# A change to a kernel

A Trainium2 kernel in raw Bass. Each change is traced through the code before it is run; then its result is given, and at the end why.

## The inputs

The reference program's inputs, by name, type and shape:

~~~text
x: float32 [4, 256, 256]
ctx_1024: float32 [4, 256, 128]
g_xattn: float32 [2]
g_ffn: float32 [2]
L0_xattn_Wq: float32 [128, 128]
L0_xattn_bq: float32 [128]
L0_xattn_Wk: float32 [128, 128]
L0_xattn_bk: float32 [128]
L0_ffn_gate_w: float32 [1408, 256]
L0_ffn_down_w: float32 [256, 704]
L0_ffn_gate_norm_w: float32 [256]
L0_ffn_down_norm_w: float32 [704]
L1_xattn_Wq: float32 [256, 2048]
L1_xattn_Wk: float32 [128, 2048]
L1_xattn_Wv: float32 [128, 2048]
L1_xattn_Wo: float32 [2048, 256]
L1_xattn_gq: float32 [128]
L1_xattn_gk: float32 [128]
L1_ffn_gate_w: float32 [64, 256]
L1_ffn_gu_w: float32 [64, 128, 256]
L1_ffn_dp_w: float32 [64, 256, 64]
L1_ffn_sh_gate_w: float32 [64, 256]
L1_ffn_sh_up_w: float32 [64, 256]
L1_ffn_sh_down_w: float32 [256, 64]
L1_ffn_sh_gate1_w: float32 [1, 256]
~~~

## The kernel

This version passes the check below. Parts that the changes do not touch are left out, as marked.

~~~python
from contextlib import ExitStack
import concourse.bass as bass
from concourse import mybir
F32 = mybir.dt.float32
F32R = mybir.dt.float32r
BF16 = mybir.dt.bfloat16
ALU = mybir.AluOpType
ACT = mybir.ActivationFunctionType
AX = mybir.AxisListType
P = 128
BATCH, SEQ, HID, CDIM = 4, 256, 256, 128
TOK = BATCH * SEQ
TILES = TOK // P
KH = HID // P
INTER = 704
HALF = INTER // 2
KI = 6
TAIL = INTER - 5 * P
# ... lines 19 to 25 left out
MAGIC = 12582912.0
# ... lines 27 to 30 left out
def flamingo_kernel(nc, x_tok, ctx_tok, ctxT, qk0, bias0, gains, gate_wT, down_wT, down_tail,
                    norm_g1, norm_g2, gqk, head_qk, head_vo, router_w, expert_w, shared_w,
                    shared_down, outT, w_rows):
    with ExitStack() as ctx:
        def sb(name, shape, dt=F32):
            return ctx.enter_context(nc.sbuf_tensor(name, shape, dt))
        def sem(name):
            return ctx.enter_context(nc.semaphore(name))
        pairs = [ctx.enter_context(nc.psum_tensor(f"bank{2 * i}", [P, 2, 512], F32)) for i in range(4)]
        bank = [pairs[i // 2][:, i % 2, :] for i in range(8)]
        def wait(engine, semaphore, value):
            if not (isinstance(value, int) and value <= 0):
                engine.wait_ge(semaphore, value)
        ident = sb("ident", [P, P])
        ones = sb("ones", [P, P])
        ones_r = sb("ones_r", [P, P], F32R)
        minus_half = sb("minus_half", [P, 8])
        minus_magic = sb("minus_magic", [P, 1])
        x = sb("x", [P, TILES, HID])
        ctxT_hi = sb("ctxT_hi", [P, TOK], F32R)
        ctxT_lo = sb("ctxT_lo", [P, TOK], F32R)
        ctx_hi = sb("ctx_hi", [P, TILES, CDIM], F32R)
        ctx_lo = sb("ctx_lo", [P, TILES, CDIM], F32R)
        gains_raw = sb("gains_raw", [P, 4])
        tg = sb("tg", [P, 4])
        spare = sb("spare", [P, 1])
        stats = sb("stats", [P, TILES, 6])
        mv = sb("mv", [P, TILES, 2])
        vare = sb("vare", [P, TILES])
        rstd = sb("rstd", [P, TILES])
        u = sb("u", [P, TILES, HID])
        xnT_hi = sb("xnT_hi", [P, KH, TOK], F32R)
        xnT_lo = sb("xnT_lo", [P, KH, TOK], F32R)
        bqk = sb("bqk", [P, 2])
# ... lines 65 to 71 stand in the diff
        wsk = sb("wsk", [P, 2])
        sc2 = sb("sc2", [P, TILES])
        negm = sb("negm", [P, TILES])
        sumh = sb("sumh", [P, TILES])
        amax2 = sb("amax2", [P, TILES])
        gqk_raw = sb("gqk_raw", [P, 2])
        gk = sb("gk", [P, 1])
        ssq = sb("ssq", [P, 2, 8])
        msq = sb("msq", [P, 8])
        rk = sb("rk", [P, 4])
        rq = sb("rq", [P, 4, 4])
        rowmax = sb("rowmax", [P, 2, 2, 2])
        shift = sb("shift", [P, 2, 2, 2])
        rowsum = sb("rowsum", [P, 2, 2, 2])
        rowinv = sb("rowinv", [P, 2, 2, 2])
        raw = sb("raw", [P, 2, 768])
        front_hi = sb("front_hi", [P, EARLY, 768], F32R)
        front_lo = sb("front_lo", [P, EARLY, 768], F32R)
        wvo_raw = sb("wvo_raw", [P, 768])
        r_raw = sb("r_raw", [P, KH, LOGC])
        s_raw = sb("s_raw", [P, 2, KH, EI])
        sdn_raw = sb("sdn_raw", [P, HID])
# ... lines 94 to 105 left out
        l_ctxT, l_ctx, l_qk0, l_small = (sem(n) for n in ("l_ctxT", "l_ctx", "l_qk0", "l_small"))
        l_gate, l_down, l_g1, l_g2, l_gqk = (sem(n) for n in ("l_gate", "l_down", "l_g1", "l_g2", "l_gqk"))
        l_router, l_shared = sem("l_router"), sem("l_shared")
        l_hqk = [sem("l_hqk0"), sem("l_hqk1")]
        l_x = [sem("l_x0"), sem("l_x1")]
        l_hvo, l_out = sem("l_hvo"), sem("l_out")
        l_exp = [sem(f"l_exp{i}") for i in range(4)]
        pool_const = sem("pool_const")
        v_const, g_ctx = sem("v_const"), sem("g_ctx")
        a_ctx, a_tg = sem("a_ctx"), sem("a_tg")
        v_link = sem("v_link")
        link_n = [0]
        def link(dve, ins):
            link_n[0] += 1
            ins.then_inc(v_link, 1)
            dve.wait_ge(v_link, link_n[0])
        g_link = sem("g_link")
# ... lines 123 to 127 left out
        v_pw1, v_pw2, v_pw4, v_pw5 = (sem(f"v_pw{i}") for i in (1, 2, 4, 5))
        g_pw1, g_pw2, g_pw3, g_pw4, g_pw5 = (sem(f"g_pw{i}") for i in range(1, 6))
        g_gain, v_sc1, v_sc2, g_sc1, g_sc2 = (sem(n) for n in ("g_gain", "v_sc1", "v_sc2", "g_sc1", "g_sc2"))
        g_u0, t_u0, a_x0 = sem("g_u0"), sem("t_u0"), sem("a_x0")
        a_n, v_u, t_u, a_u, c_u = sem("a_n"), sem("v_u"), sem("t_u"), sem("a_u"), sem("c_u")
        t_qkA, a_qkA, t_eA, v_mA, a_eA, v_nA, t_aA, a_aA, t_oA, v_xA = (sem(n) for n in (
# ... lines 134 to 141 left out
        gate_raw = sf("gate_raw", [P, KH, 2 * INTER])
        down_raw = sf("down_raw", [P, KI, HID])
        wqk0 = sf("wqk0", [P, 2, D])
        sf("beside_first_m", [P, 4 * HID])
        g1 = sf("g1", [P, HID])
        w1 = sf("w1", [P, TILES, HID])
        qT = sf("qT", [P, 2, KH, P], BF16)
        gate_t = sf("gate_t", [P, KH, 2 * INTER], BF16)
        g2 = sf("g2", [P, INTER])
        hs = sf("hs", [P, 4, INTER])
        junk = sf("junk", [P, INTER])
        w2 = sf("w2", [P, TILES, INTER])
        hT = sf("hT", [P, 2, KI, P], BF16)
        down_t = sf("down_t", [P, KI, HID], BF16)
        bctx.close()
        silu_g, h_raw = hs[:, 0:2, :], hs[:, 2:4, :]
        flat = w2[:, :, :].rearrange("p i n -> p (i n)")
        qkA = flat[:, 0:2 * TOK].rearrange("p (i n) -> p i n", i=2)
        attA = flat[:, 2 * TOK:4 * TOK].rearrange("p (b m n) -> p b m n", b=BATCH, m=2)
        attT_A = flat[:, 4 * TOK:5 * TOK].rearrange("p (s j n) -> p s j n", s=2, j=2)
        a_abs, t_abs, a_gw, a_dw = sem("a_abs"), sem("t_abs"), sem("a_gw"), sem("a_dw")
# ... lines 163 to 170 stand in the diff
        k_raw = sc("k_raw", [P, 2, 2, 2, D])
        q_raw = sc("q_raw", [P, 2, 2, 2, D])
        qh, ql = sc("qh", [P, 2, 2, SEQ], F32R), sc("ql", [P, 2, 2, SEQ], F32R)
        kh, kl = sc("kh", [P, 2, 2, SEQ], F32R), sc("kl", [P, 2, 2, SEQ], F32R)
        att = sc("att", [P, 2, 2, 2, SEQ])
        k_sq = sc("k_sq", [P, 2, 2, D])
        m_all = sc("m_all", [P, PAIRS, 2, 2, HID], F32R)
        attT_hi = sc("attT_hi", [P, 2, 2, SEQ], F32R)
        attT_lo = sc("attT_lo", [P, 2, 2, SEQ], F32R)
        o_hi, o_lo = sc("o_hi", [P, 2, SEQ], F32R), sc("o_lo", [P, 2, SEQ], F32R)
        back_hi = sc("back_hi", [P, PAIRS - EARLY, 768], F32R)
        back_lo = sc("back_lo", [P, PAIRS - EARLY, 768], F32R)
        cctx.close()
        m_hi, m_lo = m_all[:, :, 0, :, :], m_all[:, :, 1, :, :]
        t_S, t_T, t_O, t_Y, t_Q, t_K, t_TQ, t_TK, t_M = (sem(n) for n in (
            "t_S", "t_T", "t_O", "t_Y", "t_Q", "t_K", "t_TQ", "t_TK", "t_M"))
        a_exp, a_Thi, a_rawQ, a_sqQ, a_rawK, a_sqK, a_hiQ, a_hiK, a_Ohi, a_Mhi, a_Whi = (sem(n) for n in (
            "a_exp", "a_Thi", "a_rawQ", "a_sqQ", "a_rawK", "a_sqK", "a_hiQ", "a_hiK", "a_Ohi", "a_Mhi", "a_Whi"))
        v_max, v_shift_c, v_Tlo, v_Y, v_inv, v_Qlo, v_Klo, v_sqK, v_mk, v_mq, v_Olo, v_Mlo, v_gk = (
            sem(n) for n in ("v_max", "v_shift_c", "v_Tlo", "v_Y", "v_inv", "v_Qlo", "v_Klo", "v_sqK", "v_mk",
                             "v_mq", "v_Olo", "v_Mlo", "v_gk"))
        g_rk, g_rq, g_kn, g_att, v_Wlo, g_Wlo = (sem(n) for n in ("g_rk", "g_rq", "g_kn", "g_att", "v_Wlo", "g_Wlo"))
# ... lines 193 to 200 left out
        sdn_hi, sdn_lo = sd("sdn_hi", [P, HID], F32R), sd("sdn_lo", [P, HID], F32R)
        xT_end = sd("xT_end", [P, KH, TOK])
        final = sd("final", [P, 2, 2, 512])
        x_blocks = sd("x_blocks", [P, TILES, HID])
# ... lines 205 to 208 left out
        a_att, t_log, v_log, v_shift, a_wexp, v_wt, v_xT, l_xT, g_rw, a_rw, g_Elo = (sem(n) for n in (
            "a_att", "t_log", "v_log", "v_shift", "a_wexp", "v_wt", "v_xT", "l_xT", "g_rw", "a_rw", "g_Elo"))
        t_wk, a_wk, g_sg, l_wrows = sem("t_wk"), sem("a_wk"), sem("g_sg"), sem("l_wrows")
        l_wall = [sem(f"l_wall{i}") for i in range(4)]
        t_G, t_U, t_SU, t_W, t_D, t_F, a_silu, a_Ihi, a_Ehi, v_mul1, v_mul2, v_Ilo, v_Elo, v_out = (sem(n) for n in (
# ... lines 214 to 222 left out
        def bank4(i):
            return bank[i][:, :].rearrange("p (a n) -> p a n", a=2)
# ... lines 225 to 232 left out
        def split_mm(pe, out, l_hi, l_lo, r_hi_, r_lo_, start, stop):
            pe.matmul(out, l_hi, r_hi_, start=start, stop=False, skip_group_check=True)
            pe.matmul(out, l_hi, r_lo_, start=False, stop=False, skip_group_check=True)
            return pe.matmul(out, l_lo, r_hi_, start=False, stop=stop, skip_group_check=True)
        @block.sync
        def _(sp):
# ... lines 239 to 244 left out
            sp.dma_start(gate_raw[:, :, :], gate_wT).then_inc(l_gate, 16)
            sp.dma_start(g1[:, :], norm_g1.partition_broadcast(P)).then_inc(l_g1, 16)
            sp.dma_start(down_raw[:, 0:5, :], down_wT).then_inc(l_down, 16)
            sp.dma_start(down_raw[0:TAIL, 5, :], down_tail).then_inc(l_down, 16)
# ... lines 249 to 354 left out
        def _(pool):
            pool.memset(ident[:, :], 0.0).then_inc(pool_const, 1)
            pool.memset(ones[:, :], 1.0).then_inc(pool_const, 1)
            pool.memset(minus_half[:, :], -0.5).then_inc(pool_const, 1)
            pool.memset(minus_magic[:, :], -MAGIC).then_inc(pool_const, 1)
            pool.wait_ge(pool_const, 4)
            pool.affine_select(out=ident[:, :], in_=ident[:, :], compare_op=ALU.not_equal, fill=1.0, base=0,
                               pattern=[[-1, P]], channel_multiplier=1).then_inc(pool_const, 1)
            def power(asked, k, src, dst, n, done):
                pool.wait_ge(asked, k + 1)
                pool.tensor_tensor(dst, src, minus_half[:, 0:n], ALU.pow).then_inc(done, 1)
            def both_w(p):
                pool.wait_ge(l_hqk[p % 2], (p // 2) * 16 + 16)
                link_g(pool, pool.tensor_scalar(w_hi(p), raw[:, p % 2, :], 1.0, 0.0, ALU.mult, ALU.add))
# ... lines 369 to 374 left out
            def root_0(b):
                c = slice(2 * b, 2 * b + 2)
                pool.wait_ge(v_pw1, b + 1)
                pool.tensor_scalar(negm[:, c], mv[:, c, 0], -1.0, 0.0, ALU.mult, ALU.add)
                link_g(pool, pool.tensor_scalar(vare[:, c], mv[:, c, 1], 1.0, EPS, ALU.mult, ALU.add))
                pool.tensor_tensor(rstd[:, c], vare[:, c], minus_half[:, 0:2], ALU.pow).then_inc(g_pw1, 1)
            def root_1(b):
                c = slice(2 * b, 2 * b + 2)
                pool.wait_ge(v_pw2, b + 1)
                link_g(pool, pool.tensor_scalar(tinyB[:, 0, c], mv[:, c, 1], 1.0 + EPS, EPS * EPS, ALU.mult, ALU.add))
                pool.tensor_tensor(tinyB[:, 1, c], tinyB[:, 0, c], minus_half[:, 0:2], ALU.pow).then_inc(g_pw2, 1)
            def root_2(b):
                c = slice(2 * b, 2 * b + 2)
                pool.wait_ge(a_h1, 2 * b + 2)
                link_g(pool, pool.tensor_scalar(tinyB[:, 5, c], sumh[:, c], 1.0 / INTER, EPS, ALU.mult, ALU.add))
                pool.tensor_tensor(tinyB[:, 6, c], tinyB[:, 5, c], minus_half[:, 0:2], ALU.pow).then_inc(g_pw3, 1)
            def root_3(b):
                c = slice(2 * b, 2 * b + 2)
                pool.wait_ge(v_pw4, b + 1)
                pool.tensor_scalar(negm[:, c], mv[:, c, 0], -1.0, 0.0, ALU.mult, ALU.add)
                link_g(pool, pool.tensor_scalar(vare[:, c], mv[:, c, 1], 1.0, EPS, ALU.mult, ALU.add))
                link_g(pool, pool.tensor_tensor(rstd[:, c], vare[:, c], minus_half[:, 0:2], ALU.pow))
                pool.tensor_tensor(negm[:, c], negm[:, c], rstd[:, c], ALU.mult).then_inc(g_pw4, 1)
            def scale_gain(gain, loaded):
                pool.wait_ge(loaded, 16)
                pool.tensor_scalar(gain[:, :], gain[:, :], GAIN, 0.0, ALU.mult, ALU.add).then_inc(g_gain, 1)
            def scale_back_1(b):
                c = slice(2 * b, 2 * b + 2)
                pool.wait_ge(v_sc1, b + 1)
                if b == 0:
                    pool.wait_ge(v_abs, 1)
                    pool.tensor_scalar(wsk[:, 0:1], wsc[:, 0:1], 1.0 / (127.0 * GAIN), 0.0, ALU.mult, ALU.add)
# ... lines 407 to 409 left out
            def scale_back_2(b):
                c = slice(2 * b, 2 * b + 2)
                pool.wait_ge(v_sc2, b + 1)
                if b == 0:
                    pool.wait_ge(v_abs, 2)
# ... lines 415 to 419 left out
            def normalise_0(b):
                pool.wait_ge(g_pw1, b + 1)
                for i in range(2 * b, 2 * b + 2):
                    pool.tensor_scalar(u[:, i, :], x[:, i, :], negm[:, i:i + 1], rstd[:, i:i + 1], ALU.add,
                                       ALU.mult).then_inc(g_u0, 1)
            def round_gate(k):
                pool.wait_ge(v_wsi, 1)
                pool.tensor_scalar(gate_raw[:, k, :], gate_raw[:, k, :], wsi[:, 0:1], MAGIC, ALU.mult,
                                   ALU.add).then_inc(g_gr, 1)
            def times_gain(i):
                pool.wait_ge(v_h1, i + 1)
                pool.tensor_tensor(w2[:, i, :], h_raw[:, i % 2, :], g2[:, :], ALU.mult).then_inc(g_w2, 1)
            def rms_k(n):
                pool.wait_ge(v_mk, n + 1)
                wait(pool, g_kn, n)
                pool.tensor_tensor(rk[:, :], msq[:, 4:8], minus_half[:, 0:4], ALU.pow).then_inc(g_rk, 1)
                pool.wait_ge(g_rk, n + 1)
                k = k_raw[:, n % 2, :, :, :].rearrange("p t h d -> p (t h) d")
                pool.tensor_tensor(k, k, rk[:, :].unsqueeze(2).broadcast_to([P, 4, D]),
                                   ALU.mult).then_inc(g_kn, 1)
            def rms_q(n):
                wait(pool, a_exp, n * 4 - 12)
                pool.wait_ge(v_mq, n + 1)
                pool.tensor_tensor(rq[:, n % 4, :], msq[:, 0:4], minus_half[:, 0:4], ALU.pow).then_inc(g_rq, 1)
            def normalise_att(n, h):
                pool.wait_ge(v_inv, n * 2 + h + 1)
                a = att[:, n % 2, h, :, :]
# ... lines 447 to 452 stand in the diff
            normalise_0(0)
            root_0(1)
            root_0(2)
            normalise_0(1)
            normalise_0(2)
            scale_gain(g1, l_g1)
            root_0(3)
            normalise_0(3)
            round_gate(0)
            root_1(0)
            scale_gain(g2, l_g2)
            round_gate(1)
            scale_back_1(0)
            root_1(1)
            root_1(2)
            scale_back_1(1)
            pool.wait_ge(g_gain, 2)
            times_gain(0)
            rms_k(0)
            times_gain(1)
            scale_back_1(2)
# ... lines 474 to 503 left out
            def shared_gate(half):
                pool.wait_ge(a_wexp, 2 * half + 2)
                wait(pool, t_wk, half)
                link_g(pool, pool.tensor_scalar(shg[:, :], shg[:, :], 0.5, 0.5, ALU.mult, ALU.add))
                link_g(pool, pool.tensor_scalar(shcat[:, :, 0].bitcast(F32R), shg[:, :], 1.0, 0.0, ALU.mult, ALU.add))
# ... lines 509 to 564 left out
        def _(pe):
# ... lines 566 to 584 left out
            def query_key(i, h, bk):
                pe.matmul(bank[bk][:, :], wqk0[:, i, :], ctxT_raw[:, h * 512:(h + 1) * 512],
                          start=True, stop=True).then_inc(t_qkA, 1)
            def energy(b, bk):
                for m in range(2):
                    c = b * SEQ + m * P
                    mm = pe.matmul(bank4(bk)[:, m, :], qkA[:, 0, c:c + P], qkA[:, 1, b * SEQ:(b + 1) * SEQ],
                                   start=True, stop=True)
                mm.then_inc(t_eA, 1)
            def turn_att(b, bk):
                pe.wait_ge(v_nA, b + 1)
                for j in range(2):
                    for m in range(2):
                        mm = pe.transpose(bank4(bk)[:, j, m * P:(m + 1) * P],
                                          attA[:, b, m, j * P:(j + 1) * P], ident[:, :])
                mm.then_inc(t_aA, 1)
            def mix(b, bk):
                pe.wait_ge(a_aA, b + 1)
                pe.wait_ge(a_x0, b + 1)
                for t in range(2):
                    for j in range(2):
                        c = (2 * b + t) * P
# ... lines 607 to 617 stand in the diff
                    mm = pe.transpose(bank[bk][:, k * P:(k + 1) * P], w1[:, i, k * P:(k + 1) * P], ident[:, :])
                mm.then_inc(t_q1, 1)
            def half_up(i, c0, done):
                for c in (c0, c0 + 1):
                    for k in range(KH):
                        mm = pe.matmul(bank[c][:, 0:HALF], qT[:, i % 2, k, :],
                                       gate_t[:, k, c * HALF:(c + 1) * HALF], start=k == 0, stop=k == KH - 1)
                mm.then_inc(done, 1)
            def gate_0(i):
                pe.wait_ge(a_q1, i + 1)
                wait(pe, a_s1, i)
                half_up(i, 0, t_y1)
            def up_0(i):
                wait(pe, v_h1, i)
                half_up(i, 2, t_z1)
            def turn_q2(i, bk, bk2):
                pe.wait_ge(v_r2, i + 1)
                for k in range(KI):
                    n = P if k < 5 else TAIL
                    to, c = (bk, k) if k < 4 else (bk2, k - 4)
                    mm = pe.transpose(bank[to][0:n, c * P:(c + 1) * P], w2[:, i, k * P:k * P + n], ident[:, :])
                mm.then_inc(t_q2, 1)
            def down(i, bk2):
                pe.wait_ge(a_q2, i + 1)
                for k in range(KI):
                    n = P if k < 5 else TAIL
                    mm = pe.matmul(bank[bk2][:, HID:2 * HID], hT[0:n, i % 2, k, :], down_t[0:n, k, :],
                                   start=k == 0, stop=k == KI - 1)
# ... lines 646 to 733 left out
            def keep_busy(bk, times):
                for _ in range(times):
                    pe.matmul(bank[bk][:, :], ones_r[:, :], ctxT_hi[:, 0:512], start=True, stop=True)
# ... lines 737 to 742 left out
            def router(half, j, bk):
                pe.wait_ge(g_rw, 2)
                pe.wait_ge(c_u, 4 + 2 * half + 2)
                for i in range(2):
                    c = (half * 4 + 2 * j + i) * P
                    for k in range(KH):
                        both = r_both[:, k * 2 * LOGC:k * 2 * LOGC + 256]
                        pe.matmul(bank4(bk)[:, i, :], xnT_hi[:, k, c:c + P], both, start=k == 0, stop=False,
                                  skip_group_check=True)
                        mm = pe.matmul(bank4(bk)[:, i, :], xnT_lo[:, k, c:c + P], both, start=False,
                                       stop=k == KH - 1, skip_group_check=True)
                mm.then_inc(t_log, 1)
            def turn_weights(half, bk):
                pe.wait_ge(g_sg, 2 + half)
                wait(pe, v_wt, 3 * half)
                for i in range(4):
                    mm = pe.transpose(bank[bk][0:EXPERTS + 2, i * P:(i + 1) * P], chosen_all[:, i, :], ident[:, :])
# ... lines 760 to 766 left out
            def gate_mm(par, t, bk, part, done):
                for k in range(KH):
                    c = part * 256 + k * P
                    mm = split_mm(pe, bank[bk][:, :], e_hi[:, par, c:c + P], e_lo[:, par, c:c + P],
# ... lines 771 to 773 left out
            def experts_down(par, slot, t, s, start=False):
                pe.wait_ge(v_Ilo, s + 1)
                for hb in range(2):
                    c = 512 + hb * P
                    mm = split_mm(pe, bank[ACC[hb][t]][:, :], e_hi[:, par, c:c + P], e_lo[:, par, c:c + P],
                                  inter_hi[:, slot, :], inter_lo[:, slot, :], start, False)
                mm.then_inc(t_D, 1)
            pe.wait_ge(pool_const, 2)
            for _ in range(8):
                pe.matmul(bank[4][:, 0:P], ones[:, :], ones[:, :], start=True, stop=True)
            pe.wait_ge(l_ctxT, 16)
            pe.wait_ge(l_qk0, 16)
            query_key(0, 0, 4)
            query_key(1, 0, 5)
            pe.wait_ge(a_qkA, 1)
            query_key(0, 1, 4)
            pe.wait_ge(a_qkA, 2)
            energy(0, 5)
            query_key(1, 1, 6)
            pe.wait_ge(a_qkA, 3)
            energy(1, 4)
            pe.wait_ge(pool_const, 5)
            turn_rows_0(0, 7)
            pe.wait_ge(a_qkA, 4)
            energy(2, 5)
            turn_att(0, 6)
            pe.wait_ge(a_x0, 1)
            energy(3, 7)
            mix(0, 4)
            pe.wait_ge(a_eA, 6)
            turn_att(1, 5)
            turn_rows_0(1, 6)
# ... lines 806 to 820 stand in the diff
            pe.wait_ge(v_xA, 2)
            keep_busy(6, 4)
            mix(2, 6)
            turn_q1(0, 3)
            turn_q1(1, 2)
            keep_busy(1, 10)
            pe.wait_ge(a_gw, 2)
            gate_0(0)
            pe.wait_ge(a_q1, 2)
            up_0(0)
            pe.wait_ge(a_x0, 4)
            keep_busy(4, 2)
            proj_k(0, 4, True)
            gate_0(1)
            turn_q1(2, 6)
            turn_q1(3, 7)
            pe.wait_ge(v_Mlo, 1)
            proj_k(1, 5, True)
            up_0(1)
            pe.wait_ge(a_sqK, 4)
            fuse_vo(1, 4)
# ... lines 842 to 1001 left out
            def shared_up(t, bk):
                for k in range(KH):
                    mm = split_mm(pe, bank[bk][:, :], s_hi[:, k, :, :], s_lo[:, k, :, :],
# ... lines 1005 to 1007 left out
            def shared_gain(t):
                pe.matmul(bank[2 + t][:, :], ones_r[EXPERTS:EXPERTS + 2, :],
                          shT[EXPERTS:EXPERTS + 2, t * 512:(t + 1) * 512], start=True,
                          stop=True).then_inc(t_W, 1)
            def shared_down_mm(slot, t, s, start):
                pe.wait_ge(v_Ilo, s + 1)
                for hb in range(2):
                    c = slice(hb * P, (hb + 1) * P)
                    pe.matmul(bank[ACC[hb][t]][:, :], sdn_hi[:, c], inter_hi[:, slot, :], start=start, stop=False,
                              skip_group_check=True)
                    mm = pe.matmul(bank[ACC[hb][t]][:, :], sdn_lo[:, c], inter_hi[:, slot, :], start=False,
                                   stop=t == 0, skip_group_check=True)
# ... lines 1020 to 1049 left out
            def last_up(cols, bk, part, done):
                for k in range(KH):
                    c = part * 256 + k * P
                    mm = split_mm(pe, bank[bk][:, 0:256], e_hi[:, 3, c:c + P], e_lo[:, 3, c:c + P],
                                  xnT_hi[:, k, cols], xnT_lo[:, k, cols], k == 0, k == KH - 1)
                mm.then_inc(done, 1)
            def last_down(half, s):
                pe.wait_ge(v_Ilo, s + 1)
                cols = slice(half * 256, (half + 1) * 256)
                for hb in range(2):
                    c = 512 + hb * P
                    mm = split_mm(pe, bank[ACC[hb][1]][:, cols], e_hi[:, 3, c:c + P], e_lo[:, 3, c:c + P],
# ... lines 1062 to 1075 left out
        def _(act):
# ... lines 1077 to 1082 left out
            def copy_qk(i, h, k, bk):
                act.wait_ge(t_qkA, k + 1)
                act.activation(qkA[:, i, h * 512:(h + 1) * 512], bank[bk][:, :], ACT.Identity,
                               bias=bqk[:, i:i + 1]).then_inc(a_qkA, 1)
            def exp_A(b, bk):
                act.wait_ge(v_mA, b + 1)
                for m in range(2):
                    act.activation(attA[:, b, m, :], bank4(bk)[:, m, :], ACT.Exp, bias=nmA[:, b, m:m + 1],
                                   accum_out=sumA[:, b, m:m + 1]).then_inc(a_eA, 1)
            def copy_att(b, bk):
                act.wait_ge(t_aA, b + 1)
                wait(act, t_oA, b - 1)
                act.activation(attT_A[:, b % 2, :, :], bank4(bk), ACT.Copy).then_inc(a_aA, 1)
            def split_w(p):
                act.wait_ge(l_hqk[p % 2], (p // 2) * 16 + 16)
                act.activation(w_hi(p), raw[:, p % 2, :], ACT.Copy).then_inc(a_Whi, 1)
            def square_k(n, bk):
                act.wait_ge(a_rawK, n + 1)
                for c in range(4):
                    sq = bank[bk][:, c * D:(c + 1) * D]
                    act.activation(sq, sq, ACT.Square,
                                   accum_out=ssq[:, n % 2, 4 + c:5 + c]).then_inc(a_sqK, 1)
            def copy_q1(i, bk):
                act.wait_ge(t_q1, i + 1)
# ... lines 1107 to 1112 stand in the diff
                wait(act, v_h1, i - 1)
                act.activation(silu_g[:, i % 2, :].rearrange("p (c n) -> p c n", c=2), pairs[0][:, :, 0:HALF],
                               ACT.Silu, scale=tinyB[:, 4, i:i + 1]).then_inc(a_s1, 1)
            def square_h(i):
                act.wait_ge(v_h1, i + 1)
                wait(act, a_h1, i)
                act.activation(junk[:, :], h_raw[:, i % 2, :], ACT.Square, accum_out=sumh[:, i:i + 1]).then_inc(a_h1, 1)
            def copy_q2(i, bk, bk2):
                act.wait_ge(t_q2, i + 1)
                wait(act, t_y2, i - 1)
                act.activation(hT[:, i % 2, 0:4, :].rearrange("p k n -> p (k n)"), bank[bk][:, :],
                               ACT.Identity, bias=minus_magic[:, 0:1])
                act.activation(hT[:, i % 2, 4:6, :].rearrange("p k n -> p (k n)"), bank[bk2][:, 0:2 * P],
                               ACT.Identity, bias=minus_magic[:, 0:1]).then_inc(a_q2, 1)
            def normalise_1(b):
                act.wait_ge(g_pw4, b + 1)
                for i in range(2 * b, 2 * b + 2):
                    act.activation(u[:, i, :], x[:, i, :], ACT.Identity, scale=rstd[:, i:i + 1],
                                   bias=negm[:, i:i + 1]).then_inc(a_n, 1)
            def raw_q(n, bk=QBK):
                act.wait_ge(t_Q, n + 1)
                wait(act, t_TQ, n - 1)
                act.activation(q_raw[:, n % 2, :, :, :].rearrange("p t h d -> p (t h d)"), bank[bk][:, :],
                               ACT.Copy).then_inc(a_rawQ, 1)
            def square_q(n, bk=QBK):
                act.wait_ge(a_rawQ, n + 1)
                wait(act, v_mq, n - 1)
                for c in range(4):
                    sq = bank[bk][:, c * D:(c + 1) * D]
                    act.activation(sq, sq, ACT.Square,
                                   accum_out=ssq[:, n % 2, c:c + 1]).then_inc(a_sqQ, 1)
            def raw_k(n, bk=KBK):
                act.wait_ge(t_K, n + 1)
                wait(act, t_TK, n - 1)
                act.activation(k_raw[:, n % 2, :, :, :].rearrange("p t h d -> p (t h d)"), bank[bk][:, :],
# ... lines 1148 to 1152 left out
            def high_k(n, bk=KBK):
                act.wait_ge(t_TK, n + 1)
                wait(act, t_S, n * 2 - 2)
                act.activation(kh[:, :, n % 2, :], bank4(bk), ACT.Copy, scale=gk[:, 0:1]).then_inc(a_hiK, 1)
            def exps(n, h):
                act.wait_ge(v_shift_c, n + 1)
                wait(act, t_T, n * 2 - 2)
                for t in range(2):
                    act.activation(att[:, n % 2, h, t, :], bank4(SBK[h])[:, t, :], ACT.Exp,
                                   bias=shift[:, n % 2, h, t:t + 1], scale=rq[:, n % 4, t * 2 + h:t * 2 + h + 1],
                                   accum_out=rowsum[:, n % 2, h, t:t + 1]).then_inc(a_exp, 1)
            def normalise_att(n):
                act.wait_ge(v_inv, n * 2 + 2)
                for t in range(2):
                    a = att[:, n % 2, 1, t, :]
                    act.activation(a, a, ACT.Copy, scale=rowinv[:, n % 2, 1, t:t + 1]).then_inc(a_att, 1)
            def high_m(p, bk=KBK):
                act.wait_ge(t_M, p + 1)
                act.activation(m_hi[:, p, :, :], bank4(bk), ACT.Copy, scale=tg[:, 1:2]).then_inc(a_Mhi, 1)
            def weight_exps(half):
                act.wait_ge(v_shift, half + 1)
                act.activation(wexp[:, :, :], shifted[:, :, :], ACT.Exp).then_inc(a_wexp, 1)
                act.activation(shg[:, :], logits[:, :, EXPERTS], ACT.Tanh, scale=0.5).then_inc(a_wexp, 1)
            def keep_rows(half, bk):
                act.wait_ge(t_wk, half + 1)
                act.activation(w_keep[:, half, :], bank[bk][0:EXPERTS + 2, :], ACT.Copy).then_inc(a_wk, 1)
# ... lines 1179 to 1185 left out
            def silu(slot, s, q):
                act.wait_ge(t_G, q + 1)
                wait(act, v_mul1, s - 1)
                act.activation(gate_s[:, slot, :], bank[GB][:, :], ACT.Silu).then_inc(a_silu, 1)
# ... lines 1190 to 1192 left out
            def silu_shared(slot, s, t, bk):
                act.wait_ge(t_SU, t + 1)
                act.wait_ge(v_mul1, s - 1)
                act.activation(gate_s[EI:P, slot, :], bank[bk][0:EI, :], ACT.Silu).then_inc(a_silu, 1)
            def high_shared(slot, s):
                act.wait_ge(v_mul2, s + 1)
                act.activation(inter_hi[EI:P, slot, :], inter[EI:P, slot, :], ACT.Copy).then_inc(a_Ihi, 1)
            act.wait_ge(l_ctxT, 16)
            act.activation(ctxT_hi[:, :], ctxT_raw[:, :], ACT.Copy).then_inc(a_ctx, 1)
            act.wait_ge(l_small, 32)
            act.activation(tg[:, :], gains_raw[:, :], ACT.Tanh).then_inc(a_tg, 1)
            copy_qk(0, 0, 0, 4)
            copy_qk(1, 0, 1, 5)
            copy_qk(0, 1, 2, 4)
            exp_A(0, 5)
            copy_qk(1, 1, 3, 6)
            copy_rows_0(0, 7)
            exp_A(1, 4)
            copy_att(0, 6)
            exp_A(2, 5)
            act.wait_ge(l_gate, 16)
            act.activation(hs[:, :, :].rearrange("p k n -> p (k n)"),
                           gate_raw[:, :, :].rearrange("p k n -> p (k n)"), ACT.Abs,
                           accum_out=absum[:, 0:1]).then_inc(a_abs, 1)
            copy_att(1, 5)
# ... lines 1218 to 1247 stand in the diff
            raw_k(0, 4)
            copy_q1(2, 6)
            square_k(0, 4)
            raw_k(1, 5)
            silu_0(1)
            square_h(0)
            silu_0(2)
            square_k(1, 5)
# ... lines 1256 to 1265 stand in the diff
            copy_q1(5, 6)
            square_h(2)
            silu_0(4)
            square_h(3)
            copy_q2(0, 5, 6)
            square_h(4)
            copy_q2(1, 3, 2)
            high_m(1, 4)
            silu_0(5)
            copy_q1(6, 3)
            high_m(2, 5)
            split_w(3)
            silu_0(6)
            copy_q2(2, 4, 6)
            copy_q1(7, 1)
            act.wait_ge(v_gk, 1)
            high_k(0, 7)
            square_h(5)
            normalise_1(0)
            silu_0(7)
            raw_k(2, 4)
# ... lines 1287 to 1432 left out
            def last_silu(half, bk, s):
# ... lines 1434 to 1436 left out
                act.activation(gate_s[:, 1, cols], bank[bk][:, 0:256], ACT.Silu).then_inc(a_silu, 1)
# ... lines 1438 to 1447 left out
        def _(dve):
            T = tinyB
            def tile_stats(i0, i1):
                for i in range(i0, i1):
                    ins = dve.bn_stats(stats[:, i, :], x[:, i, :])
                link(dve, ins)
# ... lines 1454 to 1456 left out
            def ask_rstd(i0, i1, asked):
                dve.tensor_scalar(vare[:, i0:i1], mv[:, i0:i1, 1], EPS, None, ALU.add).then_inc(asked, 1)
# ... lines 1459 to 1472 left out
            def norm_A(b):
                dve.wait_ge(a_eA, 2 * b + 2)
                link(dve, dve.reciprocal(invA[:, b, :], sumA[:, b, :]))
# ... lines 1476 to 1479 left out
            def add_A(b, bk):
                dve.wait_ge(t_oA, b + 1)
                xb = x[:, 2 * b:2 * b + 2, :]
                dve.scalar_tensor_tensor(xb, bank4(bk), tg[:, 0:1], xb, ALU.mult, ALU.add).then_inc(v_xA, 1)
# ... lines 1484 to 1487 left out
            def times_g1(b):
                for i in range(2 * b, 2 * b + 2):
                    ins = dve.scalar_tensor_tensor(w1[:, i, :], x[:, i, :], mv[:, i, 0:1], g1[:, :], ALU.subtract,
                                                   ALU.mult)
                link(dve, ins)
            def absmax_1(b):
                c = slice(2 * b, 2 * b + 2)
                link(dve, dve.tensor_reduce(T[:, 3, c], w1[:, c, :], AX.X, ALU.max, apply_absolute_value=True))
                link(dve, dve.reciprocal(T[:, 10, c], T[:, 3, c]))
            def scales_1(b):
                c = slice(2 * b, 2 * b + 2)
                dve.wait_ge(g_pw2, b + 1)
                dve.scalar_tensor_tensor(T[:, 2, c], T[:, 10, c], 127.0, T[:, 1, c], ALU.mult,
                                         ALU.min).then_inc(v_sc1, 1)
                dve.wait_ge(v_sc1, b + 1)
            def round_1(i):
                dve.tensor_scalar(w1[:, i, :], w1[:, i, :], T[:, 2, i:i + 1], MAGIC, ALU.mult,
                                  ALU.add).then_inc(v_r1, 1)
            def weight_scale(i, bk, n):
                dve.wait_ge(t_abs, i + 1)
                dve.tensor_scalar(wsc[:, i:i + 1], bank[bk][:, 0:1], 1.0 / n, EPS, ALU.mult,
                                  ALU.max).then_inc(v_abs, 1)
# ... lines 1510 to 1521 stand in the diff
            def times_up_0(i):
                dve.wait_ge(a_s1, i + 1)
                dve.wait_ge(t_z1, i + 1)
                wait(dve, a_h1, i - 1)
                wait(dve, g_w2, i - 1)
                dve.scalar_tensor_tensor(h_raw[:, i % 2, :].rearrange("p (c n) -> p c n", c=2),
                                         pairs[1][:, :, 0:HALF], T[:, 4, i:i + 1],
                                         silu_g[:, i % 2, :].rearrange("p (c n) -> p c n", c=2), ALU.mult,
                                         ALU.mult).then_inc(v_h1, 1)
            def absmax_2(i):
                dve.wait_ge(g_w2, i + 1)
                dve.tensor_reduce(amax2[:, i:i + 1], w2[:, i, :], AX.X, ALU.max,
                                  apply_absolute_value=True).then_inc(v_amax, 1)
            def scales_2(b):
                c = slice(2 * b, 2 * b + 2)
                dve.wait_ge(v_amax, 2 * b + 2)
                link(dve, dve.reciprocal(T[:, 11, c], amax2[:, c]))
                dve.wait_ge(g_pw3, b + 1)
                dve.scalar_tensor_tensor(sc2[:, c], T[:, 11, c], 127.0, T[:, 6, c], ALU.mult,
                                         ALU.min).then_inc(v_sc2, 1)
                dve.wait_ge(v_sc2, b + 1)
            def round_2(i):
                dve.tensor_scalar(w2[:, i, :], w2[:, i, :], sc2[:, i:i + 1], MAGIC, ALU.mult,
                                  ALU.add).then_inc(v_r2, 1)
            def add_down(i, bk2):
                dve.wait_ge(t_y2, i + 1)
                dve.wait_ge(g_sc2, i // 2 + 1)
                dve.scalar_tensor_tensor(x[:, i, :], bank[bk2][:, HID:2 * HID], T[:, 7, i:i + 1], x[:, i, :],
                                         ALU.mult, ALU.add).then_inc(v_xB, 1)
# ... lines 1551 to 1555 left out
            def first_mean_k(n):
                dve.wait_ge(a_sqK, n * 4 + 4)
                wait(dve, g_rk, n)
                dve.tensor_scalar(msq[:, 4:8], ssq[:, n % 2, 4:8], 1.0 / D, EPS, ALU.mult, ALU.add).then_inc(v_mk, 1)
# ... lines 1560 to 1567 left out
            def mean_k(n):
# ... lines 1569 to 1571 left out
                for c in range(4):
                    k = k_raw[:, n % 2, c // 2, c % 2, :]
                    dve.tensor_tensor_reduce(out=k_sq[:, c // 2, c % 2, :], in0=k, in1=k, scale=1.0, scalar=0.0,
                                             op0=ALU.mult, op1=ALU.add,
                                             accum_out=ssq[:, n % 2, 4 + c:5 + c]).then_inc(v_sqK, 1)
                wait(dve, g_rk, n)
                dve.wait_ge(v_sqK, n * 4 - 4)
                dve.tensor_scalar(msq[:, 4:8], ssq[:, n % 2, 4:8], 1.0 / D, EPS, ALU.mult, ALU.add).then_inc(v_mk, 1)
            def mean_q(n):
                dve.wait_ge(a_sqQ, n * 4 + 4)
                wait(dve, g_rq, n)
                dve.tensor_scalar(msq[:, 0:4], ssq[:, n % 2, 0:4], 1.0 / D, EPS, ALU.mult, ALU.add).then_inc(v_mq, 1)
# ... lines 1584 to 1600 left out
            def add_output(b):
                dve.wait_ge(t_Y, 16 * b + 16)
                xb = x[:, 2 * b:2 * b + 2, :]
                dve.tensor_tensor(xb, bank4(YBK), xb, ALU.add).then_inc(v_Y, 1)
# ... lines 1605 to 1611 left out
            def take_logits(half, j, bk):
# ... lines 1613 to 1615 left out
                link(dve, dve.tensor_copy(logits[:, 2 * j:2 * j + 2, :], bank4(bk)[:, :, 0:LOGC]))
                dve.tensor_tensor(logits[:, 2 * j:2 * j + 2, :], bank4(bk)[:, :, LOGC:2 * LOGC],
                                  logits[:, 2 * j:2 * j + 2, :], ALU.add).then_inc(v_log, 1)
            def best_eight(half):
# ... lines 1620 to 1622 left out
                link(dve, ins)
# ... lines 1624 to 1627 left out
            def choose():
# ... lines 1629 to 1632 left out
                link(dve, ins)
                link(dve, dve.tensor_tensor(chosen[:, :, :], struck[:, :, :], lg, ALU.not_equal))
            def sum_weights(half):
                dve.wait_ge(a_wexp, 2 * half + 2)
                link(dve, dve.tensor_tensor(chosen[:, :, :], chosen[:, :, :], wexp[:, :, :], ALU.mult))
                link(dve, dve.tensor_reduce(wsum[:, :], chosen[:, :, :], AX.X, ALU.add))
# ... lines 1639 to 1647 left out
            def times_up(slot, s, q):
                dve.wait_ge(a_silu, s + 1)
                dve.wait_ge(t_U, q + 1)
                dve.tensor_tensor(prod[:, slot, :], gate_s[:, slot, :], bank[UB][:, :],
                                  ALU.mult).then_inc(v_mul1, 1)
            def shared_times_up(slot, s, bk):
                dve.wait_ge(a_silu, s + 1)
                dve.tensor_tensor(prod[EI:P, slot, :], gate_s[EI:P, slot, :], bank[bk][EI:P, :],
                                  ALU.mult).then_inc(v_mul1, 1)
            def times_shared(slot, s, t):
# ... lines 1658 to 1660 left out
                dve.tensor_tensor(inter[EI:P, slot, :], prod[EI:P, slot, :], bank[2 + t][EI:P, :],
# ... lines 1662 to 1674 left out
                                  ALU.subtract).then_inc(v_Ilo, 1)
            dve.wait_ge(pool_const, 5)
            dve.tensor_copy(ones_r[:, :], ones[:, :]).then_inc(v_const, 1)
            dve.wait_ge(l_x[0], 16)
            stats_0(0)
            stats_0(1)
            dve.wait_ge(l_x[1], 16)
            stats_0(2)
            max_A(0, 5)
            stats_0(3)
            norm_A(0)
            max_A(1, 4)
            max_A(2, 5)
            norm_A(1)
            max_A(3, 7)
            norm_A(2)
            dve.wait_ge(a_tg, 1)
            add_A(0, 4)
            stats_1(0)
            weight_scale(0, 4, 2 * INTER * HID)
            dve.wait_ge(g_gain, 1)
# ... lines 1696 to 1703 stand in the diff
            round_1(0)
# ... lines 1705 to 1712 stand in the diff
            stats_1(2)
            round_1(2)
            low_w(0)
            times_g1(2)
            round_1(3)
            low_w(1)
            low_m(0, 5)
            times_up_0(0)
            absmax_1(2)
            dve.wait_ge(l_gqk, 16)
# ... lines 1723 to 1734 stand in the diff
            times_up_0(2)
            round_1(5)
            absmax_2(1)
            stats_1(3)
            scales_2(0)
            times_up_0(3)
            round_2(0)
            times_g1(3)
            round_2(1)
            times_up_0(4)
            absmax_1(3)
            absmax_2(2)
            scales_1(3)
            absmax_2(3)
            round_1(6)
            add_down(0, 6)
            scales_2(1)
            low_m(1, 4)
            round_2(2)
            round_1(7)
            add_down(1, 2)
# ... lines 1756 to 1810 left out
            for g in range(GROUPS):
# ... lines 1812 to 1842 left out
                if g in (10, 17):
                    dve.wait_ge(v_Y, 1 + g // 17)
                    link(dve, tile_stats(g // 17 * 2, g // 17 * 2 + 2))
# ... lines 1846 to 1883 left out
            def finish(t):
                for hb in range(2):
                    dve.wait_ge(t_F, 4 * t + hb + 1)
                    dve.scalar_tensor_tensor(final[:, hb, t, :], bank[ACC[hb][t]][:, :], tg[:, 3:4],
                                             xT_end[:, hb, t * 512:(t + 1) * 512], ALU.mult, ALU.add).then_inc(v_out, 1)
            for q in range(2, 24):
                products(q, q % 2, q, q, q // 4)
                if q in (2, 3, 4, 5):
                    link(dve, tile_stats(q + 2, q + 3))
# ... lines 1893 to 1949 left out
            def last_up(half, bk, s):
# ... lines 1951 to 1954 left out
                dve.tensor_tensor(inter[:, 1, cols], prod[:, 1, cols], bank[bk][:, 0:256], ALU.mult).then_inc(v_mul2, 1)
# ... lines 1956 to 1967 left out
def kernel(**inputs):
# ... lines 1969 to 1974 left out
    def parts(v):
# ... lines 1976 to 1980 left out
    wo = a["L1_xattn_Wo"].reshape(PAIRS, 2, D, HID).transpose(0, 2, 1, 3).reshape(PAIRS, D, 2 * HID)
    gu = a["L1_ffn_gu_w"].reshape(EPAIRS, 2, 2, EI, KH, P).transpose(0, 5, 2, 4, 1, 3).reshape(EPAIRS, P, 512)
    dp = a["L1_ffn_dp_w"].reshape(EPAIRS, 2, HID, EI).transpose(0, 1, 3, 2).reshape(EPAIRS, P, HID)
    router = np.concatenate([a["L1_ffn_gate_w"], a["L1_ffn_sh_gate1_w"],
                             np.zeros((1, HID), np.float32)], 0).T
    downT = a["L0_ffn_down_w"].T
    arrays = {
        "x_tok": tiles(a["x"].reshape(TOK, HID)),
# ... lines 1989 to 1993 left out
        "gate_wT": parts(a["L0_ffn_gate_w"].T),
        "down_wT": parts(downT[:5 * P]),
# ... lines 1996 to 2001 left out
        "router_w": parts(router),
        "expert_w": np.concatenate([gu, dp], 2),
        "shared_w": np.stack([parts(a["L1_ffn_sh_gate_w"].T), parts(a["L1_ffn_sh_up_w"].T)], 1),
# ... lines 2005 to 2015 left out
    return np.ascontiguousarray(outT.reshape(HID, TOK).T).reshape(BATCH, SEQ, HID)
~~~

## The check

Each version is built for the chip and then run in the instruction-level simulator with its race detector on. The run must end, and the outputs must be finite and agree with the reference within bounds. A version can fail by a data race, a semaphore race, a deadlock, NaN or inf, wrong values, a read of memory that it has not written, or a refusal by the build. The simulator fills memory that was never written with NaN and refuses most reads of bytes that still belong to an earlier tile. The race detector takes semaphore waits and drains, with what follows from them, as order. Queue order serves between TensorE's matmuls and transposes, except in the row-tile case below; on another engine it does not order a compute instruction's write after an earlier compute instruction's read, whatever the distance. It also counts as data races, when nothing orders them, two engines on one PSUM bank and 32-partition quadrant, reads included; two matmuls from different row tiles of one tiling mode into one bank and quadrant; and two Pool instructions in which different Q7 cores both read or both write the same 16 partitions, the cores being counted from each operand's start partition. A wait on an engine's compute instruction covers its earlier compute instructions. Most reads of SBUF or PSUM bytes last written under another tensor's name are refused, padding included.

## Change 1, to the kernel above

~~~diff
--- before.py
+++ after.py
@@ -65,7 +65,7 @@
         nmA = sb("nmA", [P, BATCH, 2])
         sumA = sb("sumA", [P, BATCH, 2])
         invA = sb("invA", [P, BATCH, 2])
-        absum = sb("absum", [P, 3])
+        absum = sb("absum", [P, 2])
         wsc = sb("wsc", [P, 2])
         wsi = sb("wsi", [P, 2])
         tinyB = sb("tinyB", [P, 12, TILES])
@@ -163,8 +163,8 @@
         t_q1, a_q1, t_y1, t_z1, a_s1, v_h1, a_h1 = (sem(n) for n in (
             "t_q1", "a_q1", "t_y1", "t_z1", "a_s1", "v_h1", "a_h1"))
         v_r2, t_q2, a_q2, t_y2, v_xB = (sem(n) for n in ("v_r2", "t_q2", "a_q2", "t_y2", "v_xB"))
-        v_wsi, g_gr, v_gr, v_dr, v_r1, v_amax, g_w2, v_abs = (sem(n) for n in (
-            "v_wsi", "g_gr", "v_gr", "v_dr", "v_r1", "v_amax", "g_w2", "v_abs"))
+        v_wsi, g_gr, v_dr, v_r1, v_amax, g_w2, v_abs = (sem(n) for n in (
+            "v_wsi", "g_gr", "v_dr", "v_r1", "v_amax", "g_w2", "v_abs"))
         cctx = ExitStack()
         def sc(name, shape, dt=F32):
             return cctx.enter_context(nc.sbuf_tensor(name, shape, dt))
@@ -447,6 +447,7 @@
                 pool.tensor_tensor(a, a, rowinv[:, n % 2, h, :].unsqueeze(2).broadcast_to([P, 2, SEQ]),
                                    ALU.mult).then_inc(g_att, 1)
             pool.wait_ge(pool_const, 5)
+            pool.memset(down_raw[TAIL:P, 5, :], 0.0).then_inc(pool_const, 1)
             pool.wait_ge(a_ctx, 1)
             pool.tensor_tensor(ctxT_lo[:, :], ctxT_raw[:, :], f(ctxT_hi[:, :]), ALU.subtract).then_inc(g_ctx, 1)
             root_0(0)
@@ -607,11 +608,8 @@
                         mm = pe.matmul(bank4(bk)[:, t, :], xT[:, j, c:c + P], attT_A[:, b % 2, j, :],
                                        start=j == 0, stop=j == 1)
                 mm.then_inc(t_oA, 1)
-            def sum_abs(parts, bk):
-                for n, (rows, c) in enumerate(parts):
-                    mm = pe.matmul(bank[bk][:, 0:1], ones[0:rows, :], absum[0:rows, c:c + 1],
-                                   start=n == 0, stop=n == len(parts) - 1, skip_group_check=True)
-                mm.then_inc(t_abs, 1)
+            def sum_abs(c, bk):
+                pe.matmul(bank[bk][:, 0:1], ones[:, :], absum[:, c:c + 1], start=True, stop=True).then_inc(t_abs, 1)
             def turn_q1(i, bk):
                 pe.wait_ge(v_r1, i + 1)
                 for k in range(KH):
@@ -806,15 +804,15 @@
             pe.wait_ge(v_xA, 1)
             keep_busy(4, 2)
             pe.wait_ge(a_abs, 1)
-            sum_abs([(P, 0)], 4)
+            sum_abs(0, 4)
             turn_rows_0(2, 3)
             pe.wait_ge(a_aA, 2)
             turn_att(2, 5)
             pe.wait_ge(v_abs, 1)
             turn_rows_0(3, 4)
             mix(1, 6)
-            pe.wait_ge(a_abs, 3)
-            sum_abs([(P, 1), (TAIL, 2)], 7)
+            pe.wait_ge(a_abs, 2)
+            sum_abs(1, 7)
             turn_att(3, 2)
             pe.wait_ge(a_aA, 3)
             fuse_vo(0, 5)
@@ -1107,6 +1105,9 @@
                 wait(act, t_z1, i - 1)
                 act.activation(qT[:, i % 2, :, :].rearrange("p k n -> p (k n)"), bank[bk][:, 0:HID], ACT.Identity,
                                bias=minus_magic[:, 0:1]).then_inc(a_q1, 1)
+            def turn_gate(k):
+                act.wait_ge(g_gr, k + 1)
+                act.activation(gate_t[:, k, :], gate_raw[:, k, :], ACT.Sign, bias=minus_magic[:, 0:1]).then_inc(a_gw, 1)
             def silu_0(i):
                 act.wait_ge(t_y1, i + 1)
                 act.wait_ge(g_sc1, i // 2 + 1)
@@ -1218,30 +1219,25 @@
             exp_A(3, 7)
             copy_rows_0(1, 6)
             act.wait_ge(l_down, 32)
+            act.wait_ge(pool_const, 6)
             act.wait_ge(a_abs, 1)
-            act.activation(hs[:, 0:2, :].rearrange("p k n -> p (k n)")[:, 0:5 * HID],
-                           down_raw[:, 0:5, :].rearrange("p k n -> p (k n)"), ACT.Abs,
+            act.activation(hs[:, 0:3, :].rearrange("p k n -> p (k n)")[:, 0:KI * HID],
+                           down_raw[:, :, :].rearrange("p k n -> p (k n)"), ACT.Abs,
                            accum_out=absum[:, 1:2]).then_inc(a_abs, 1)
-            act.wait_ge(a_abs, 2)
-            act.activation(hs[0:TAIL, 0, 0:HID], down_raw[0:TAIL, 5, :], ACT.Abs,
-                           accum_out=absum[0:TAIL, 2:3]).then_inc(a_abs, 1)
             copy_att(2, 5)
             split_w(0)
             copy_att(3, 2)
             copy_rows_0(2, 3)
             act.wait_ge(a_tg, 1)
             high_m(0, 5)
-            act.wait_ge(pool_const, 5)
-            act.wait_ge(v_gr, 1)
-            act.activation(gate_t[:, 0, :], gate_raw[:, 0, :], ACT.Identity, bias=minus_magic[:, 0:1]).then_inc(a_gw, 1)
+            turn_gate(0)
             act.activation(spare[:, :], tg[:, 0:1], ACT.Silu)
             copy_q1(0, 3)
-            act.wait_ge(v_gr, 2)
-            act.activation(gate_t[:, 1, :], gate_raw[:, 1, :], ACT.Identity, bias=minus_magic[:, 0:1]).then_inc(a_gw, 1)
+            turn_gate(1)
             copy_q1(1, 2)
             split_w(1)
             copy_rows_0(3, 4)
-            act.wait_ge(a_abs, 3)
+            act.wait_ge(a_abs, 2)
             silu_0(0)
             act.wait_ge(l_ctx, 16)
             act.activation(ctx_hi[:, :, :], ctx_raw[:, :, :], ACT.Copy).then_inc(a_ctx, 1)
@@ -1256,10 +1252,7 @@
             copy_q1(3, 7)
             square_h(1)
             act.wait_ge(v_dr, 1)
-            act.activation(down_t[0:TAIL, 5, :], down_raw[0:TAIL, 5, :], ACT.Identity,
-                           bias=minus_magic[0:TAIL, 0:1])
-            act.activation(down_t[:, 0:5, :], down_raw[:, 0:5, :], ACT.Identity,
-                           bias=minus_magic[:, 0:1]).then_inc(a_dw, 1)
+            act.activation(down_t[:, :, :], down_raw[:, :, :], ACT.Sign, bias=minus_magic[:, 0:1]).then_inc(a_dw, 1)
             split_w(2)
             silu_0(3)
             copy_q1(4, 5)
@@ -1510,12 +1503,9 @@
                 dve.wait_ge(v_abs, i + 1)
                 dve.reciprocal(wsi[:, i:i + 1], wsc[:, i:i + 1]).then_inc(v_wsi, 1)
                 dve.wait_ge(v_wsi, i + 1)
-            def clip_above(src, scale):
-                return dve.tensor_scalar(src, src, scale, 1.0, ALU.mult, ALU.min)
-            def clip_below(src):
-                return dve.tensor_scalar(src, src, -1.0, MAGIC, ALU.max, ALU.add)
-            def clip_both(src):
-                return dve.tensor_scalar(src, src, MAGIC + 1.0, MAGIC - 1.0, ALU.min, ALU.max)
+            def round_down():
+                dve.tensor_scalar(down_raw[:, :, :], down_raw[:, :, :], wsi[:, 1:2], MAGIC, ALU.mult,
+                                  ALU.add).then_inc(v_dr, 1)
             def low_w(p):
                 dve.wait_ge(a_Whi, p + 1)
                 dve.tensor_tensor(w_lo(p), raw[:, p % 2, :], f(w_hi(p)), ALU.subtract).then_inc(v_Wlo, 1)
@@ -1696,8 +1686,6 @@
             times_g1(0)
             norm_A(3)
             absmax_1(0)
-            dve.wait_ge(g_gr, 1)
-            clip_both(gate_raw[:, 0, :]).then_inc(v_gr, 1)
             add_A(1, 6)
             scales_1(0)
             stats_1(1)
@@ -1705,8 +1693,6 @@
             times_g1(1)
             round_1(1)
             absmax_1(1)
-            dve.wait_ge(g_gr, 2)
-            clip_both(gate_raw[:, 1, :]).then_inc(v_gr, 1)
             add_A(2, 6)
             weight_scale(1, 7, INTER * HID)
             scales_1(1)
@@ -1723,12 +1709,9 @@
             dve.tensor_scalar(gk[:, :], gqk_raw[:, 0:1], gqk_raw[:, 1:2], float(D) ** -0.5, ALU.mult,
                               ALU.mult).then_inc(v_gk, 1)
             first_mean_k(0)
-            clip_above(down_raw[0:TAIL, 5, :], wsi[0:TAIL, 1:2])
-            link(dve, clip_above(down_raw[:, 0:5, :], wsi[:, 1:2]))
             scales_1(2)
             times_up_0(1)
-            clip_below(down_raw[0:TAIL, 5, :])
-            clip_below(down_raw[:, 0:5, :]).then_inc(v_dr, 1)
+            round_down()
             round_1(4)
             absmax_2(0)
             add_A(3, 6)
~~~

### Trace

1. The hunks, in order.
- `absum` shrinks from [P, 3] to [P, 2].
- Semaphore `v_gr` is removed.
- Pool gains `memset(down_raw[TAIL:P, 5, :], 0.0)`, a sixth increment of `pool_const`.
- `sum_abs` becomes one full-height matmul into `bank[bk][:, 0:1]`.
- PE calls `sum_abs(0, 4)` and `sum_abs(1, 7)`; the `a_abs` wait drops from 3 to 2.
- ACT gains `turn_gate(k)`: waits on `g_gr`, writes `gate_t` with `ACT.Sign`.
- ACT takes one Abs over all of `down_raw` into `hs[:, 0:3]` after `pool_const` 6; the tail Abs goes; `turn_gate` replaces two Identity ops and the waits on `pool_const` 5 and `v_gr`; the `a_abs` wait drops to 2.
- ACT writes `down_t[:, :, :]` with one Sign.
- DVE: the three clip helpers give way to `round_down`.
- DVE: both `clip_both` calls go, with their `g_gr` waits.
- DVE: `clip_above`, its `link` and `clip_below` give way to `round_down()`.

2. The memset's bytes. TAIL = 704 − 640 = 64, so it writes partitions 64..127 of slice 5. The DMAs write `down_raw[:, 0:5, :]` and `down_raw[0:TAIL, 5, :]`. Those ranges are disjoint from the memset, so no order between them is needed. The start partition 64 is a quadrant start, and the operand is SBUF, which Pool may write. No earlier tensor is shown on those bytes; the definition of `sf` is left out.

3. Pool neighbours of the memset. The check counts Q7 cores from each operand's start partition, so partitions 64..127 fall to cores 0..3 here, against cores 4..7 in a full-height op. Does another Pool instruction write the same partitions unordered? Before it stand four full-height memsets and `affine_select`. `pool.wait_ge(pool_const, 5)` directly precedes the new memset and covers all five.

4. The instruction after it is `pool.tensor_tensor(ctxT_lo[:, :], ...)`, which writes all 128 partitions. Its only wait is `pool.wait_ge(a_ctx, 1)`. ACT raises `a_ctx` to 1 after `act.wait_ge(l_ctxT, 16)` and one copy, long before `act.wait_ge(pool_const, 6)`. That wait therefore carries nothing about the memset. Pool never waits for `pool_const` 6 in the printed lines. The Trainium skill, GPSIMD Engine Reference, states that consecutive Pool instructions are no barrier between cores: each core starts the next instruction when its own share is done. Partitions 64..79 are written by core 0 in the memset and by core 4 in the `ctxT_lo` write, with nothing ordering the two. The check's rule names two Pool instructions in which different cores both write the same 16 partitions, and it does not require the same bytes. This pair meets the rule on every schedule. `root_0(0)` waits on `v_pw1`, raised by DVE statistics of `x`, which also does not follow from the memset, so its write of `negm` is a second such pair.

5. `pool_const` counts. The increments are four memsets (1..4), `affine_select` (5) and the new memset (6). Increment 5 is issued after Pool's wait for 4, and increment 6 after Pool's wait for 5. A wait for 5 on PE or DVE is thus always met by `affine_select`, and ACT's wait for 6 only by the memset. No ambiguous wait is added. The dropped `act.wait_ge(pool_const, 5)` is covered by the earlier wait for 6, which also orders `minus_magic` before `turn_gate(0)`.

6. The down Abs. The input is 6 × 256 = 1536 elements per partition. The output view `hs[:, 0:3, :]` holds 3 × 704 = 2112, cut to `KI * HID` = 1536, in bounds. All bytes read are written: DMAs under `l_down` 32, memset under `pool_const` 6. The write over `hs` follows the gate Abs through `act.wait_ge(a_abs, 1)`. It now reaches `hs[:, 2, 0:128]`, which is `h_raw[:, 0]`. DVE first writes that in `times_up_0(0)` after `a_s1` ≥ 1, and `silu_0(0)` follows `act.wait_ge(a_abs, 2)`. That wait closes the overlap.

7. `a_abs` and the sums. There are two increments now, and both final waits ask for 2. `sum_abs(1, 7)` reads `absum[:, 1:2]`, written on all 128 partitions by the accumulator output; column 2 is no longer named. The zero rows add nothing, so the total over 5 × 128 + 64 = 704 rows matches the divisor `INTER * HID`. Each matmul has `start=True`, and `t_abs` still counts 1 then 2.

8. Gate values. `round_gate` leaves MAGIC + n with n = round(w·s), exact since MAGIC = 1.5 × 2^23 gives unit spacing. The bias −MAGIC yields n exactly, and Sign gives −1, 0 or 1, equal to clipping n to [−1, 1] provided Sign maps zero to zero. The Trainium skill, ScalarE: Activation LUTs, lists sign among the functions with a 1 ULP budget, but does not give its value at zero. `turn_gate(0)` waits `g_gr` ≥ 1 and `turn_gate(1)` waits ≥ 2, matching `round_gate(0)` and `round_gate(1)`. `g_gain` and other increments lie between them on other semaphores. The two `g_gr` increments come in the order the old DVE waits relied on.

9. Removed DVE waits. `dve.wait_ge(g_gr, 1)` carried Pool's progress through `normalise_0(3)`, which reads `x` tiles 6 and 7. Later DVE writes of `x`: `add_A(1, 6)` waits `t_oA` ≥ 2, and `mix(1, ..)` waits `a_x0` ≥ 2; `add_A(3, 6)` follows `mix` of batch 3, whose body waits `a_x0` ≥ 4. The link from `a_x0` back to `g_u0` runs through `copy_rows_0` and `turn_rows_0`, which are left out. `dve.wait_ge(g_gain, 1)` stays for `g1`. `scales_1` keeps its own `g_pw2` wait.

10. `round_down`. It rewrites all of `down_raw` in place after ACT's Abs read it. The chain is `a_abs` 2 → `sum_abs(1, 7)` → `t_abs` 2 → `weight_scale(1, 7, ..)`, which precedes it on DVE and ends in `dve.wait_ge(v_wsi, i + 1)`. That orders the Abs, the memset and `wsi[:, 1:2]`. The dropped `link` joined only the two clip stages. Zero rows become MAGIC, then 0 in `down_t[64:128, 5, :]`, which `down` never reads since it uses `down_t[0:n, k, :]` with n = 64. `act.wait_ge(v_dr, 1)` precedes the Sign, and `a_dw` still gets one increment.

11. Weighing. Counts, shapes, written bytes and arithmetic hold, with a small doubt on Sign at zero that could only show at the final comparison. The fault of step 4 comes near the start of the run and does not depend on timing: the memset from partition 64 and the full-height `ctxT_lo` write have different cores on partitions 64..127 and no wait between them. The remaining uncertainty is whether the detector applies that rule to different tensors; its wording speaks of partitions only. The forecast is a data race reported between those two Pool instructions.

Verdict before the run: it fails with a data race (chance of passing: 36 in 100).

### Result

The version failed with a data race.

~~~text
RaceCondition: Serialization hazard (Pool instruction with Q7 core 0 writing SBUF partitions 64-79 then Pool instruction with Q7 core 4 writing SBUF partitions 64-79): the earlier instruction is Pool instruction #11 and engine Pool is only synchronized with Pool instructions through #10 when the current instruction issues; two Q7 cores both reading, or both writing, the same 16 SBUF partitions at the same time can corrupt data and hang the Pool engine (seen on trn2 hardware). Make the Pool engine wait for the earlier instruction's completion before it issues the current one.
Earlier instruction:
I-548 :  PL Memset wait:S[pool_const]>=5 out=[dt.float32@down_raw_set+99584:[[1536, 64], [1, 256]]] mode=Const constant=0  update:S[pool_const]++1
Current instruction:
I-550 :  PL TensorTensor wait:S[a_ctx]>=1 out=[dt.float32r@ctxT_lo_set:[[1024, 128], [1, 1024]]] in=[dt.float32@ctxT_raw_set:[[1024, 128], [1, 1024]], dt.float32@ctxT_hi_set:[[1024, 128], [1, 1024]]] op=AluOpType.subtract  update:S[g_ctx]++1
~~~

## Trying a fix

Step 4 found this fault. Instruction #11 is I-548, the memset (core 0, partitions 64-79); I-550, the `ctxT_lo` write (core 4), waits only for `a_ctx`, leaving Pool synchronized through #10. A Pool wait for `pool_const` 6 must precede it; this also covers `root_0`.

~~~diff
--- before.py
+++ after.py
@@ -449,4 +449,5 @@
             pool.wait_ge(pool_const, 5)
             pool.memset(down_raw[TAIL:P, 5, :], 0.0).then_inc(pool_const, 1)
+            pool.wait_ge(pool_const, 6)
             pool.wait_ge(a_ctx, 1)
             pool.tensor_tensor(ctxT_lo[:, :], ctxT_raw[:, :], f(ctxT_hi[:, :]), ALU.subtract).then_inc(g_ctx, 1)
~~~

The memset raises `pool_const` from 5 to 6 without needing any other engine, so the wait always ends and orders every later Pool instruction after it. No count or space changes. The remaining risk is a fault the early stop hid: an order that the removed `v_gr` and `g_gr` waits carried through left-out lines, or Sign giving a nonzero value at zero. The printed chains look closed, so passing is likely. Chance of passing: 78 in 100.

The patched version passed the check.

The run confirms that the wait cures the fault and that the other hunks of the change pass the check together; none was tested alone, and the patched version was not run on a chip. The wait follows the memset directly, so it adds little order beyond the need. It gives up the overlap of the memset with the Pool instructions after it, and no part of the change.

## Why change 1 failed

The deciding rule comes from the check: two Pool instructions may not, unordered, have different Q7 cores both write or both read the same 16 partitions, with cores counted from each operand's start partition. Before the change, `pool.wait_ge(pool_const, 5)` stood after the last constant, only `pool.wait_ge(a_ctx, 1)` came between it and the `ctxT_lo` write, and all these instructions started at partition 0.

The message says that such a pair can corrupt data and hang the Pool engine, as seen on trn2. The Trainium skill, GPSIMD Engine Reference, confirms that consecutive Pool instructions are no barrier.

The trace in hindsight. Steps 3 and 4 decided it, and they hold. The result settles the doubt of step 11: the rule applies across different tensors. Step 2 rested on the left-out `sf` and step 9 on the left-out `copy_rows_0` and `turn_rows_0`; the patched version keeps those lines and the check accepted them. It also keeps `ACT.Sign`, and its outputs agree within bounds, which closes the doubt of step 8 for the simulator only. Step 10 is wrong that the dropped `link` joined only the two clip stages: its wait also covered the earlier DVE instructions, `first_mean_k(0)` among them. The patched version passes without it.

To carry over. When a change adds a Pool instruction, count its cores from each operand's start partition. Where a different core of another Pool instruction writes the same 16 partitions that it writes, or reads the same 16 that it reads, even in another tensor, check that a wait, direct or through other waits, or an explicit drain orders the earlier instruction's completion before the later one issues.
